# A change to a kernel

A Trainium2 kernel in raw Bass for eight cores. Each change is traced through the code before it is run; then its result is given, and at the end why.

## The inputs

From the reference program:

~~~python
kernel_name = 'mk_adj_preln_d1_adj_r2_b5b278'
_drawn_inputs = setup_inputs
def setup_inputs(seed: int=0):
    np.random.seed(seed)
    _w = jnp.asarray
    def _rec_inputs():
        import jax
        import jax.numpy as jnp
        _gk = jax.random.key(seed)
        x = -0.0001538 + 1 * jax.random.normal(jax.random.fold_in(_gk, 1), (8, 1024, 384), jnp.float32)
        _a = jax.random.bernoulli(jax.random.fold_in(_gk, 2), 0.00195312, (8, 1024, 1024))
        _af = _a.astype(jnp.float32)
        _af = _af * jax.random.uniform(jax.random.fold_in(_gk, 3), (8, 1024, 1024), jnp.float32, 0.05, 0.999992)
        adj = _af
        return (x, adj)
    x, adj = _rec_inputs()
    def _L0_gnn_setup():
        import jax, jax.numpy as jnp
        import numpy as np
        B, N, D, H = (8, 512, 384, 12)
        HD = D // H
        def _split_heads(x):
            b, n, _ = x.shape
            return x.reshape(b, n, H, HD).transpose(0, 2, 1, 3)
        key = jax.random.key(seed)
        ks = jax.random.split(key, 10)
        input_graph = jax.random.normal(ks[0], (B, N, D), dtype=jnp.float32)
        u = jax.random.uniform(ks[1], (B, N, N), dtype=jnp.float32)
        keep = jax.random.uniform(ks[2], (B, N, N)) < 0.15
        adj = jnp.where(keep, u, 0.0)
        s = 1.0 / np.sqrt(D)
        Wq = jax.random.normal(ks[3], (D, D), dtype=jnp.float32) * s
        bq = jnp.zeros((D,), dtype=jnp.float32)
        Wk = jax.random.normal(ks[4], (D, D), dtype=jnp.float32) * s
        bk = jnp.zeros((D,), dtype=jnp.float32)
        Wv = jax.random.normal(ks[5], (D, D), dtype=jnp.float32) * s
        bv = jnp.zeros((D,), dtype=jnp.float32)
        beta = jnp.asarray(0.1, dtype=jnp.float32)
        return {'input_graph': input_graph, 'adj': adj, 'Wq': Wq, 'bq': bq, 'Wk': Wk, 'bk': bk, 'Wv': Wv, 'bv': bv, 'beta': beta}
    _L0_gnn_all = _L0_gnn_setup()
    _L0_gnn_in = {k: v for k, v in _L0_gnn_all.items() if k in ('Wq', 'bq', 'Wk', 'bk', 'Wv', 'bv', 'beta')}
    del _L0_gnn_all
    return {'x': x, 'adj': adj, 'L0_gnn_Wq': _L0_gnn_in['Wq'], 'L0_gnn_bq': _L0_gnn_in['bq'], 'L0_gnn_Wk': _L0_gnn_in['Wk'], 'L0_gnn_bk': _L0_gnn_in['bk'], 'L0_gnn_Wv': _L0_gnn_in['Wv'], 'L0_gnn_bv': _L0_gnn_in['bv'], 'L0_gnn_beta': _L0_gnn_in['beta']}
def setup_inputs(seed=0):
    import zlib
    import numpy as np
    out = dict(_drawn_inputs(seed))
    spreads = {'L0_gnn_bq': (0.0, 0.776), 'L0_gnn_bk': (0.0, 0.8), 'L0_gnn_bv': (0.0, 0.1)}
    factors = {}
    for name, (base, spread) in spreads.items():
        noise = np.random.default_rng([zlib.crc32(name.encode()), seed]).standard_normal(out[name].shape)
        drawn = base * np.exp(spread * noise) if base else spread * noise
        out[name] = jnp.asarray(drawn.astype(out[name].dtype))
    for name, factor in factors.items():
        out[name] = (out[name] * factor).astype(out[name].dtype)
    return out
~~~

## The kernel

This version passes the check below. Parts that the changes do not touch are left out, as marked.

~~~python
import math
from contextlib import ExitStack
import concourse.bass as bass
from concourse import mybir
B, N, D, H = 8, 1024, 384, 12
HD = D // H
P = 128
NT = N // P
KC = D // P
GH = P // HD
NG = H // GH
CW = 512
NHALF = N // CW
TPH = CW // P
EPS = 1e-5
SCALE = 1.0 / math.sqrt(HD)
MASKED = 9.0e15
BIG = 3.0e38
TERMS = ((0, 0), (1, 0), (0, 1))
SK = len(TERMS) * HD
PAIR = 2
PAIRS = NT // PAIR
S_SLOTS = 2
P_SLOTS = 4
T_SLOTS = 2 * GH
UNITS = H * NT
PAIR_UNITS = PAIR * H
GROUP_UNITS = PAIR * GH
GROUPS = UNITS // GROUP_UNITS
BLOCKS = 2 * KC * NHALF
K_BLOCKS = KC * NHALF
LAST_UNITS = UNITS - GROUP_UNITS
ROUND = 4
ROUNDS = UNITS // ROUND
WEIGH_FROM = 3
T_BANKS = 3
K0, K1, Q0, Q1 = range(4)
BLOCK_ORDER = ((K0, 0), (Q0, 0), (K0, 1), (Q0, 1), (K1, 0), (K1, 1), (K0, 2), (K1, 2), (Q0, 2),
               (Q1, 0), (Q1, 1), (Q1, 2))
FIRST_OF_HALF1 = BLOCK_ORDER.index((K1, 0))
TURN_DURING = BLOCK_ORDER.index((Q0, 1))
LOW_LAST = (0, 2, 1)
FIRST_TILES = 2
W_PIECES = ((0, 1), (1, KC))
ADD_FROM = (0, 1, 2, 4, 5, GROUPS - 1)
LATE_V = 2
EARLY_BLOCKS = BLOCKS - KC
STD_TILES = ((0, 2), (2, TPH), (TPH, NT))
WARM_UP = 12
WARM_AFTER = 2
X_TILES = ((0, 2), (2, TPH), (TPH, NT))
DMA = 16
STACKED = DMA * len(TERMS)
DVE_MASKS = 2
def piece(c):
    return 0 if c == 0 else 1
def unit(u):
    pair, r = divmod(u, PAIR_UNITS)
    h, s = divmod(r, PAIR)
    if u >= LAST_UNITS:
        s, j = divmod(u - LAST_UNITS, GH)
        h = H - GH + j
    return PAIR * pair + s, h, s
def turned_to(u):
    t, h, s = unit(u)
    return (t // PAIR * H + h) % T_SLOTS, s
def visit(q):
    w = q - WEIGH_FROM
    return divmod(w, 2) if 0 <= w < 2 * (GROUPS - 1) else None
def finished(q):
    n, half = divmod(q - WEIGH_FROM, 2)
    return n if half == 1 and 0 <= n < GROUPS - 1 else None
def turned_order():
    order = []
    def turn(u, half):
        if 0 <= u < UNITS:
            order.append((u, half))
# ... lines 78 to 94 left out
    banks, last, here = {}, {}, {}
# ... lines 96 to 100 left out
T_BANK, T_BEFORE = turned_order()
def gnn_layer_kernel(nc, x, adj, Wq, bq, Wk, bk, Wv, bv, beta, out):
    fp32, f32r = mybir.dt.float32, mybir.dt.float32r
    ALU, ACT = mybir.AluOpType, mybir.ActivationFunctionType
    x_t, out_t, adj_t_rows = (a.rearrange("(p t) d -> p t d", t=NT) for a in (x, out, adj))
    ctx = ExitStack()
    with ctx:
        def sb(name, shape, where=ctx):
            return where.enter_context(nc.sbuf_tensor(name, shape, fp32))
        def bank(name, banks=1):
            return ctx.enter_context(nc.psum_tensor(name, [P, banks, CW], fp32))
        def sem(name):
            return ctx.enter_context(nc.semaphore(name))
        ident = sb("ident", [P, P])
        b_k, nbq = (sb(n, [P, KC]) for n in ("b_k", "nbq"))
        b_rows = sb("b_rows", [2 * KC, P])
        b_v = sb("b_v", [P, D])
# ... lines 118 to 132 left out
        ks = sb("ks", [SK, H, N])
        with ExitStack() as early:
            w_raw = [sb(f"w_raw{i}", [P, KC, D], early) for i in range(3)]
        qs = sb("qs", [SK, H, CW])
        with ExitStack() as early:
            wk = sb("wk", [P, 2, KC, D], early)
            k_stage = [sb("k_stage0", [P, 2, N], early)]
            hT0 = sb("hT0", [P, 2, KC, TPH, P], early)
            wv = sb("wv", [P, 2, KC, D], early)
            k_stage += [sb("k_stage1", [P, 2, N], early)]
            sb("unused", [P, CW], early)
            hT1 = sb("hT1", [P, 2, KC, TPH, P], early)
            wq = sb("wq", [P, 2, KC, D], early)
            k_stage += [sb("k_stage2", [P, 2, N], early)]
        q_stage = xb[:].rearrange("p t d -> p (t d)").rearrange("p (c s n) -> p c s n", s=2, c=KC)
        with ExitStack() as units:
            prob = [sb(f"prob{i}", [P, N], units) for i in range(P_SLOTS)]
            pT = [sb(f"pT{i}", [P, NT, PAIR, P], units) for i in range(T_SLOTS)]
        pT = pT[:4] + pT[-1:] + pT[4:-1]
        def stage(s, c, part):
            return k_stage[c][:, part, CW * s:CW * (s + 1)] if s < Q0 else q_stage[:, c, part]
        def by_key(a):
            return a[:].rearrange("p (k t) -> p t k", t=NT)
        def by_tile(a):
            return a[:].rearrange("p (t k) -> p t k", t=NT)
        def h_half(part, i, half):
            return (hT0, hT1)[half][:, part, i]
        def h_tile(part, t):
            return (hT0, hT1)[t // TPH][:, part, :, t % TPH]
        ps_s = bank("ps_s", 2 * S_SLOTS)
        ps_t = [bank(f"ps_t{i}") for i in range(T_BANKS)]
        ps_o = bank("ps_o")
        ps_h = (*ps_t, ps_o)
        ps_v = (ps_o, ps_t[2])
        def kq_bank(m):
            return ps_s[:, m % 4] if m < EARLY_BLOCKS else ps_o[:, 0]
        x_ld = [sem(f"x_ld{i}") for i in range(len(X_TILES))]
# ... lines 170 to 183 left out
        wv_hi, wv_lo = sem("wv_hi"), sem("wv_lo")
        kq_mm = sem("kq_mm")
        kq_hi, kq_lo = sem("kq_hi"), sem("kq_lo")
        st_k = [[sem(f"st_k{c}{j}") for j in range(GH)] for c in range(KC)]
        st_q0 = [[sem(f"st_q0{c}{j}") for j in range(GH)] for c in range(KC)]
        st_q1 = [sem(f"st_q1{j}") for j in range(GH)]
        v_mm, v_ev = sem("v_mm"), sem("v_ev")
        v_copied, v_biased = sem("v_copied"), sem("v_biased")
# ... lines 192 to 211 left out
        block = ctx.enter_context(nc.Block())
        def stack_q0(queue, c, j):
            for g, (_, b) in enumerate(TERMS):
                queue.dma_start(qs[HD * g:HD * (g + 1), GH * c + j, :],
                                stage(Q0, c, b)[HD * j:HD * (j + 1)]).then_inc(st_q0[c][j], DMA)
        @block.sync
        def _(sp):
            def load_x(i):
                tiles = slice(*X_TILES[i])
                sp.dma_start(xb[:, tiles, :], x_t[:, tiles, :]).then_inc(x_ld[i], DMA)
            def load_w(i, src, ld):
                sp.dma_start(w_raw[i][:], src.rearrange("(p c) n -> p c n", c=KC)).then_inc(ld, DMA)
            load_x(0)
            load_x(1)
            load_w(0, Wk, wk_ld)
            load_w(1, Wq, wq_ld)
            for i, src in enumerate((bk, bq)):
                sp.dma_start(b_rows[KC * i:KC * (i + 1), :], src.rearrange("(c p) -> c p", p=P)).then_inc(b_ld, DMA)
            load_x(2)
            load_w(2, Wv, wv_ld)
            sp.dma_start(nbeta[:], beta.rearrange("(o n) -> o n", o=1).to_broadcast([P, 1])).then_inc(beta_ld, DMA)
            for t in range(DVE_MASKS):
                sp.dma_start(adj_early[t][:], adj_t_rows[:, t, :]).then_inc(adj_early_ld, DMA)
            sp.dma_start(b_v[:], bv.rearrange("(o n) -> o n", o=1).to_broadcast([P, D])).then_inc(bv_ld, DMA)
            def stack_k(c, j):
                for g, (a, _) in enumerate(TERMS):
                    sp.dma_start(ks[HD * g:HD * (g + 1), GH * c + j, :],
                                 k_stage[c][HD * j:HD * (j + 1), a]).then_inc(st_k[c][j], DMA)
            for c in range(KC):
                sp.wait_ge(kq_lo, BLOCK_ORDER.index((K1, c)) + 1)
                for j in range(GH):
                    stack_k(c, j)
            sp.wait_ge(kq_lo, BLOCK_ORDER.index((Q0, KC - 1)) + 1)
            for j in range(GH):
                stack_q0(sp, KC - 1, j)
            def stack_q1(j):
                for g, (_, b) in enumerate(TERMS):
                    sp.dma_start(qs[HD * g:HD * (g + 1), j::GH, :],
                                 q_stage[HD * j:HD * (j + 1), :, b]).then_inc(st_q1[j], DMA)
            def rows(a, pair):
                return a[:, PAIR * pair:PAIR * (pair + 1), :]
            for pair in range(PAIRS):
                if pair >= 1:
                    sp.wait_ge(out_st, DMA * pair)
                sp.dma_start(x_res[:], rows(x_t, pair)).then_inc(xr_ld, DMA)
                if pair == 1:
                    for j in range(GH):
                        sp.wait_ge(qk_done, PAIR_UNITS * pair + PAIR * (H - GH + j + 1))
                        if j == 0:
                            sp.wait_ge(kq_lo, BLOCKS)
                        stack_q1(j)
                if pair == PAIRS - 1:
                    sp.wait_ge(res_done, GROUPS - 1)
                    sp.dma_start(rows(out_t, pair)[:, :, 0:D - P], x_res[:, :, 0:D - P]).then_inc(out_st, DMA)
                    for s in range(PAIR):
                        sp.wait_ge(last_res_done, s + 1)
                        sp.dma_start(rows(out_t, pair)[:, s, D - P:D], x_res[:, s, D - P:D]).then_inc(out_st, DMA)
                else:
                    sp.wait_ge(res_done, NG * (pair + 1))
                    sp.dma_start(rows(out_t, pair), x_res[:]).then_inc(out_st, DMA)
            sp.wait_ge(out_st, DMA * (PAIRS + PAIR))
        @block.gpsimd
        def _(pool):
# ... lines 275 to 279 left out
            def load_adj(t):
                pool.dma_start(adj_t[:], adj_t_rows[:, t, :]).then_inc(adj_ld, DMA)
            def invert_std(i):
                part = slice(*STD_TILES[i])
                pool.wait_ge(ve_done, i + 1)
                nc.gpsimd.tensor_tensor(rstd[:, part], veps[:, part], expo[:, part], ALU.pow).then_inc(rstd_done, 1)
# ... lines 286 to 288 left out
            for c in range(KC):
                pool.wait_ge(wk_hi, piece(c) + 1)
                cols = slice(P * c, P * (c + 1))
                nc.gpsimd.tensor_tensor(wk[:, 1, :, cols].bitcast(f32r), w_raw[0][:, :, cols], wk[:, 0, :, cols],
                                        ALU.subtract).then_inc(wk_lo, 1)
            invert_std(2)
            load_adj(DVE_MASKS)
            for c in range(KC - 1):
                pool.wait_ge(kq_lo, BLOCK_ORDER.index((Q0, c)) + 1)
                if c == 0:
                    pool.wait_ge(wk_lo, KC)
                    pool.wait_ge(wq_lo, KC)
                else:
                    pool.wait_ge(wv_lo, 1)
                for j in range(GH):
                    stack_q0(pool, c, j)
            def add_x(n):
                pair, g = divmod(n, NG)
                pool.wait_ge(o_done, n + 1)
                pool.wait_ge(xr_ld, DMA * (pair + 1))
                cols = x_res[:, :, P * g:P * (g + 1)]
                nc.gpsimd.tensor_tensor(cols, o_sb[n % 2][:], cols, ALU.add).then_inc(res_done, 1)
            def finish_late():
                pool.wait_ge(bv_ld, DMA)
                for t in range(NT - LATE_V, NT):
                    pool.wait_ge(v_copied, t - (NT - LATE_V) + 1)
                    nc.gpsimd.tensor_tensor(v[:, t, :], v[:, t, :], b_v[:], ALU.add).then_inc(v_biased, 1)
            pool.wait_ge(m_done, DVE_MASKS)
            for t in range(DVE_MASKS, NT):
                m = mask[t % (2 * PAIR)]
                pool.wait_ge(adj_ld, DMA * (t - DVE_MASKS + 1))
                if t >= 2 * PAIR:
                    pool.wait_ge(max_done, PAIR_UNITS * (t // PAIR - 1))
                nc.gpsimd.tensor_scalar(by_tile(m), by_key(adj_t), 0.0, MASKED, ALU.is_le, ALU.mult).then_inc(m_part, 1)
                pool.wait_ge(m_part, 2 * (t - DVE_MASKS) + 1)
                nc.gpsimd.tensor_scalar(adj_t[:], adj_t[:], nbeta[:, 0:1], None, ALU.mult).then_inc(m_part, 1)
                pool.wait_ge(m_part, 2 * (t - DVE_MASKS) + 2)
                nc.gpsimd.tensor_tensor(by_tile(m), by_tile(m), by_key(adj_t), ALU.add).then_inc(m_done, 1)
                if t + 1 < NT:
                    pool.wait_ge(m_done, t + 1)
                    load_adj(t + 1)
                if t == DVE_MASKS:
# ... lines 331 to 335 left out
        def _(act):
            def split_wk(n):
                cols = slice(P * W_PIECES[n][0], P * W_PIECES[n][1])
                act.wait_ge(wk_ld, DMA)
                nc.scalar.copy(wk[:, 0, :, cols].bitcast(f32r), w_raw[0][:, :, cols]).then_inc(wk_hi, 1)
            def split_wq(n):
                cols = slice(P * W_PIECES[n][0], P * W_PIECES[n][1])
                act.wait_ge(wq_ld, DMA)
                nc.scalar.activation(wq[:, 0, :, cols].bitcast(f32r), w_raw[1][:, :, cols], ACT.Copy,
                                     scale=-SCALE).then_inc(wq_hi, 1)
            def split_h(t):
                act.wait_ge(ht_mm, t + 1)
                nc.scalar.activation(h_tile(0, t).bitcast(f32r),
                                     ps_h[t % 4][:, 0, 0:D].rearrange("p (c n) -> p c n", c=KC),
                                     ACT.Relu).then_inc(h_hi, 1)
            def stage_high(m):
                s, c = BLOCK_ORDER[m]
                act.wait_ge(kq_mm, m + 1)
                if m == 0:
                    act.wait_ge(b_moved, 2)
                if s == Q1:
                    for j in range(GH):
                        act.wait_ge(st_q0[c][j], STACKED)
                nc.scalar.activation(stage(s, c, 0).bitcast(f32r), kq_bank(m), ACT.Identity,
                                     bias=(b_k if s < Q0 else nbq)[:, c:c + 1]).then_inc(kq_hi, 1)
            split_h(0)
            split_h(1)
# ... lines 363 to 371 left out
            for t in range(TPH, NT):
                split_h(t)
            act.wait_ge(wv_ld, DMA)
            nc.scalar.copy(wv[:, 0].bitcast(f32r), w_raw[2][:]).then_inc(wv_hi, 1)
            for m in range(3, EARLY_BLOCKS):
                stage_high(m)
            def copy_v(t):
                act.wait_ge(v_mm, t + 1)
                nc.scalar.copy(v[:, t, :], ps_v[t % 2][:, 0, 0:D]).then_inc(v_copied, 1)
            def exponentials(u):
                t, h, s = unit(u)
                pair = t // PAIR
                act.wait_ge(max_done, u + 1)
                if u % PAIR_UNITS == 0 and pair >= 2:
                    act.wait_ge(ri_done, NG * (pair - 1))
                p = prob[u % P_SLOTS]
                nc.scalar.activation(p[:], p[:], ACT.Exp, bias=nmax[pair % 2][:, s, h:h + 1], scale=-1.0,
                                     accum_out=rsum[pair % 2][:, s, h:h + 1]).then_inc(exp_done, 1)
            def move_pt(u, half):
                act.wait_ge(t_done[half], u + 1)
                if u >= 2 * GROUP_UNITS:
                    act.wait_ge(pv_done, u // GROUP_UNITS - 1)
                if u in (4, 8):
                    for j in range(GH):
                        act.wait_ge(st_k[u // 4][j], STACKED)
                slot, s = turned_to(u)
                nc.scalar.copy(pT[slot][:, TPH * half:TPH * (half + 1), s],
                               ps_t[T_BANK[u, half]][:, 0].rearrange("p (k n) -> p k n", k=TPH)).then_inc(pt_moved[half], 1)
            def move_o(n):
                act.wait_ge(pv_done, n + 1)
                if n >= 2:
                    act.wait_ge(ot_done, n - 1)
                nc.scalar.copy(oT[n % 2][:], ps_o[:, 0, 0:PAIR * P].rearrange("p (s n) -> p s n", s=PAIR)).then_inc(o_moved, 1)
            def move_last_o(s):
                act.wait_ge(last_pv_done, s + 1)
                if s == 0:
                    act.wait_ge(ot_done, GROUPS - 2)
                nc.scalar.copy(oT[(GROUPS - 1) % 2][:, s], ps_s[:, s, 0:P]).then_inc(last_o_moved, 1)
            def move(u):
                if u >= 0:
                    move_pt(u, 1)
            for q in range(ROUNDS):
                u = ROUND * q
                exponentials(u)
                n = finished(q)
                if n is not None:
                    move_o(n)
                if q == 0:
                    copy_v(NT - LATE_V)
                exponentials(u + 1)
                if q == 0:
                    copy_v(NT - 1)
                if q < WEIGH_FROM:
                    stage_high(EARLY_BLOCKS + q)
                move(u - 2)
                move(u - 1)
                move(u)
                exponentials(u + 2)
                move(u + 1)
                exponentials(u + 3)
            move(UNITS - 2)
            move_o(GROUPS - 2)
            move_last_o(0)
            move(UNITS - 1)
            move_last_o(1)
        @block.vector
        def _(dve):
            def statistics(t):
                for i, (first, _) in enumerate(X_TILES):
                    if t == first:
                        dve.wait_ge(x_ld[i], DMA)
                nc.vector.bn_stats(stats[:, t, :], xb[:, t, :]).then_inc(bn_done, 1)
            def moments(i):
                tiles, part = range(*STD_TILES[i]), slice(*STD_TILES[i])
                for t in tiles:
                    dve.wait_ge(bn_done, t + 1)
                    nc.vector.bn_aggr(mv[:, t, :], stats[:, t, :]).then_inc(mv_done, 1)
                dve.wait_ge(mv_done, part.stop)
                nc.vector.tensor_scalar(veps[:, part], mv[:, part, 1], EPS, None, ALU.add).then_inc(ve_done, 1)
            def normalise(t):
                for i, (first, _) in enumerate(STD_TILES):
                    if t == first:
                        dve.wait_ge(rstd_done, i + 1)
                nc.vector.tensor_scalar(xb[:, t, :], xb[:, t, :], mv[:, t, 0:1], rstd[:, t:t + 1],
                                        ALU.subtract, ALU.mult).then_inc(xn_done, 1)
            def split_h(t):
                dve.wait_ge(h_hi, t + 1)
                nc.vector.scalar_tensor_tensor(h_tile(1, t).bitcast(f32r),
                                               ps_h[t % 4][:, 0, 0:D].rearrange("p (c n) -> p c n", c=KC), 0.0,
                                               h_tile(0, t), ALU.max, ALU.subtract).then_inc(h_lo, 1)
            def stage_low(m):
                s, c = BLOCK_ORDER[m]
                dve.wait_ge(kq_hi, m + 1)
                nc.vector.scalar_tensor_tensor(stage(s, c, 1).bitcast(f32r), kq_bank(m),
                                               (b_k if s < Q0 else nbq)[:, c:c + 1], stage(s, c, 0),
                                               ALU.add, ALU.subtract).then_inc(kq_lo, 1)
            def split_wq(c):
                cols = slice(P * c, P * (c + 1))
                dve.wait_ge(wq_hi, piece(c) + 1)
                nc.vector.scalar_tensor_tensor(wq[:, 1, :, cols].bitcast(f32r), w_raw[1][:, :, cols], -SCALE,
                                               wq[:, 0, :, cols], ALU.mult, ALU.subtract).then_inc(wq_lo, 1)
            def move_v(t):
                dve.wait_ge(v_mm, t + 1)
                nc.vector.tensor_tensor(v[:, t, :], ps_v[t % 2][:, 0, 0:D], b_v[:], ALU.add).then_inc(v_ev, 1)
            def make_mask(t):
                if t == 0:
                    dve.wait_ge(adj_early_ld, DMA * DVE_MASKS)
                nc.vector.tensor_scalar(by_tile(mask[t]), by_key(adj_early[t]), 0.0, MASKED, ALU.is_le, ALU.mult).then_inc(m_set, 1)
                dve.wait_ge(m_set, t + 1)
                nc.vector.scalar_tensor_tensor(by_tile(mask[t]), by_key(adj_early[t]), nbeta[:, 0:1], by_tile(mask[t]),
                                               ALU.mult, ALU.add).then_inc(m_done, 1)
            for i in range(2):
                for t in range(*STD_TILES[i]):
# ... lines 485 to 490 left out
            dve.wait_ge(b_mm, 1)
            nc.vector.tensor_copy(b_k[:], ps_s[:, 3, 0:KC]).then_inc(b_moved, 1)
            nc.vector.tensor_scalar(nbq[:], ps_s[:, 3, KC:2 * KC], -SCALE, None, ALU.mult).then_inc(b_moved, 1)
            split_wq(0)
            for t in range(TPH, NT):
                statistics(t)
            moments(2)
            split_wq(1)
            stage_low(0)
            for t in range(TPH, NT):
                normalise(t)
            stage_low(1)
            for t in range(TPH, NT):
                split_h(t)
            stage_low(2)
            stage_low(3)
            split_wq(2)
            stage_low(4)
            dve.wait_ge(wv_hi, 1)
            nc.vector.tensor_tensor(wv[:, 1].bitcast(f32r), w_raw[2][:], wv[:, 0], ALU.subtract).then_inc(wv_lo, 1)
            dve.wait_ge(beta_ld, DMA)
            nc.vector.tensor_scalar(nbeta[:], nbeta[:], -1.0, None, ALU.mult).then_inc(c_neg, 1)
            dve.wait_ge(c_neg, 1)
            for m in range(5, EARLY_BLOCKS):
                if m - 5 < DVE_MASKS:
                    make_mask(m - 5)
                stage_low(m)
            dve.wait_ge(bv_ld, DMA)
            for t in range(NT - LATE_V):
                move_v(t)
            def masked_max(u):
                t, h, s = unit(u)
                dve.wait_ge(qk_done, u + 1)
                if u >= P_SLOTS:
                    dve.wait_ge(t_done[1], u - P_SLOTS + 1)
                if h == 0:
                    dve.wait_ge(m_done, t + 1)
                b = 2 * (u % S_SLOTS)
                nc.vector.tensor_tensor_reduce(
                    out=prob[u % P_SLOTS][:], in0=ps_s[:, b:b + 2, :],
                    in1=mask[t % (2 * PAIR)][:].rearrange("p (a n) -> p a n", a=2), scale=1.0, scalar=BIG,
                    op0=ALU.add, op1=ALU.min, accum_out=nmax[t // PAIR % 2][:, s, h:h + 1]).then_inc(max_done, 1)
            def move_pt(u, half):
                dve.wait_ge(t_done[half], u + 1)
                if u >= 2 * GROUP_UNITS:
                    dve.wait_ge(pv_done, u // GROUP_UNITS - 1)
                if u in (4, 8):
                    for j in range(GH):
                        dve.wait_ge(st_k[u // 4][j], STACKED)
                slot, s = turned_to(u)
                nc.vector.tensor_copy(pT[slot][:, TPH * half:TPH * (half + 1), s],
                                      ps_t[T_BANK[u, half]][:, 0].rearrange("p (k n) -> p k n", k=TPH)).then_inc(pt_moved[half], 1)
            def invert_sums(n):
                pair, g = divmod(n, NG)
                dve.wait_ge(exp_done, GROUP_UNITS * (n + 1))
                if n >= 2:
                    dve.wait_ge(o_done, n - 1)
                nc.vector.reciprocal(rinv[n % 2][:], rsum[pair % 2][:, :, GH * g:GH * (g + 1)]).then_inc(ri_done, 1)
            def divide(n):
                dve.wait_ge(ri_done, n + 1)
                dve.wait_ge(ot_done, n + 1)
                if n >= 2:
                    dve.wait_ge(res_done, n - 1)
                nc.vector.tensor_tensor(o_sb[n % 2][:].rearrange("p s (h d) -> p (s h) d", h=GH),
                                        ps_t[T_BANK[n, "o"]][:, 0, 0:PAIR * P].rearrange("p (h d) -> p h d", d=HD),
                                        rinv[n % 2][:].rearrange("p s h -> p (s h)").unsqueeze(2).to_broadcast([P, PAIR * GH, HD]),
                                        ALU.mult).then_inc(o_done, 1)
            def invert_last_sums(s):
                dve.wait_ge(exp_done, LAST_UNITS + GH * (s + 1))
                if s == 0:
                    dve.wait_ge(o_done, GROUPS - 2)
                nc.vector.reciprocal(rinv[(GROUPS - 1) % 2][:, s], rsum[(PAIRS - 1) % 2][:, s, H - GH:H]).then_inc(last_ri_done, 1)
            def divide_last(s):
                dve.wait_ge(last_ri_done, s + 1)
                dve.wait_ge(last_ot_done, s + 1)
                if s == 0:
                    dve.wait_ge(res_done, GROUPS - 2)
                nc.vector.tensor_tensor(o_sb[(GROUPS - 1) % 2][:, s].rearrange("p (h d) -> p h d", h=GH),
                                        ps_s[:, 2 + s, 0:P].rearrange("p (h d) -> p h d", d=HD),
                                        rinv[(GROUPS - 1) % 2][:, s].unsqueeze(2).to_broadcast([P, GH, HD]),
                                        ALU.mult).then_inc(last_o_done, 1)
            def add_last_x(s):
                dve.wait_ge(last_o_done, s + 1)
                if s == 0:
                    dve.wait_ge(xr_ld, DMA * PAIRS)
                cols = x_res[:, s, D - P:D]
                nc.vector.tensor_tensor(cols, o_sb[(GROUPS - 1) % 2][:, s], cols, ALU.add).then_inc(last_res_done, 1)
            def move(u):
                if u >= 0:
                    move_pt(u, 0)
            for q in range(ROUNDS):
# ... lines 582 to 585 left out
                move(u - 1)
                masked_max(u + 2)
                move(u)
                if q < WEIGH_FROM:
                    stage_low(EARLY_BLOCKS + q)
                masked_max(u + 3)
                move(u + 1)
                n = finished(q)
# ... lines 594 to 606 left out
        def _(pe):
            pe.wait_ge(c_set, 3)
            def warm(times):
                for _ in range(times):
                    nc.tensor.matmul(ps_s[:, 1, 0:P], ident[:], ident[:], start=True, stop=True)
            def turn_h(t):
                pe.wait_ge(xn_done, t + 1)
                if t >= 4:
                    pe.wait_ge(h_lo, t - 3)
                for c in range(KC):
                    last = nc.tensor.transpose(ps_h[t % 4][:, 0, P * c:P * (c + 1)],
                                               xb[:, t, :].rearrange("p (n c) -> p c n", c=KC)[:, c], ident[:])
                last.then_inc(ht_mm, 1)
            def order_of_terms(m):
                return LOW_LAST if m < FIRST_OF_HALF1 else tuple(range(len(TERMS)))
            def project_kq(m, n):
                s, c = BLOCK_ORDER[m]
                half, w = s % 2, (wk if s < Q0 else wq)
                a, b = TERMS[n]
                terms = order_of_terms(m)
                if n == 0:
                    if m == EARLY_BLOCKS:
                        pe.wait_ge(v_copied, 1)
                    elif m > EARLY_BLOCKS:
                        pe.wait_ge(kq_lo, m)
                    elif m >= 4:
                        pe.wait_ge(kq_lo, m - 3)
                    if m == 3:
                        pe.wait_ge(b_moved, 2)
                if m == FIRST_OF_HALF1:
                    pe.wait_ge(h_lo if b else h_hi, NT)
                if s == K0:
                    pe.wait_ge(wk_lo if a else wk_hi, c + 1 if a else piece(c) + 1)
                if s == Q0:
                    pe.wait_ge(wq_lo if a else wq_hi, c + 1 if a else piece(c) + 1)
                for i in range(KC):
                    last = nc.tensor.matmul(kq_bank(m), w[:, a, i, P * c:P * (c + 1)].bitcast(f32r),
                                            h_half(b, i, half).bitcast(f32r),
                                            start=(n == i == 0), stop=(n == terms[-1] and i == KC - 1))
                if n == terms[-1]:
                    last.then_inc(kq_mm, 1)
            def project_first(n, tiles):
                a, b = TERMS[n]
                pe.wait_ge(wk_lo if a else wk_hi, 1)
                pe.wait_ge(h_lo if b else h_hi, tiles.stop)
                for i in range(KC):
                    last = nc.tensor.matmul(ps_s[:, 0, P * tiles.start:P * tiles.stop], wk[:, a, i, 0:P].bitcast(f32r),
                                            hT0[:, b, i, tiles.start:tiles.stop].bitcast(f32r),
                                            start=(n == i == 0), stop=(n == LOW_LAST[-1] and i == KC - 1))
                if n == LOW_LAST[-1] and tiles.stop == TPH:
                    last.then_inc(kq_mm, 1)
            def turn_biases():
                pe.wait_ge(b_ld, 2 * DMA)
                nc.tensor.transpose(ps_s[:, 3, 0:2 * KC], b_rows[:], ident[0:2 * KC, 0:2 * KC]).then_inc(b_mm, 1)
            def project_v(t):
                if t == 0:
                    pe.wait_ge(wv_lo, 1)
                if t >= 2:
                    pe.wait_ge(v_ev, t - 1)
                for n, (a, b) in enumerate(TERMS):
                    for i in range(KC):
                        last = nc.tensor.matmul(ps_v[t % 2][:, 0, 0:D], h_tile(a, t)[:, i].bitcast(f32r),
                                                wv[:, b, i].bitcast(f32r),
                                                start=(n == i == 0), stop=(n == len(TERMS) - 1 and i == KC - 1))
                last.then_inc(v_mm, 1)
            def scores(u):
                t, h, s = unit(u)
                if u == 0:
                    for j in range(GH):
                        pe.wait_ge(st_k[0][j], STACKED)
                if t == 0:
                    pe.wait_ge(st_k[h // GH][h % GH], STACKED)
                    pe.wait_ge(st_q0[h // GH][h % GH], STACKED)
                if t == TPH and h < GH:
                    pe.wait_ge(st_q1[h], STACKED)
                if u == 0:
                    pe.wait_ge(kq_lo, EARLY_BLOCKS)
                if u >= S_SLOTS:
                    pe.wait_ge(max_done, u - S_SLOTS + 1)
                for k in range(NHALF):
                    last = nc.tensor.matmul(ps_s[:, 2 * (u % S_SLOTS) + k],
                                            qs[:, h, P * (t % TPH):P * (t % TPH + 1)].bitcast(f32r),
                                            ks[:, h, CW * k:CW * (k + 1)].bitcast(f32r), start=True, stop=True)
                last.then_inc(qk_done, 1)
            def wait_bank(turned):
                last = T_BEFORE[turned]
                if last is None:
                    if T_BANK[turned] == 2:
                        pe.wait_ge(v_copied, LATE_V)
                elif last[1] == "o":
                    pe.wait_ge(o_done, last[0] + 1)
                else:
                    pe.wait_ge(pt_moved[last[1]], last[0] + 1)
            def turn_probs(u, half):
                if half == 0:
                    pe.wait_ge(exp_done, u + 1)
                wait_bank((u, half))
                for k in range(TPH):
                    cols = slice(CW * half + P * k, CW * half + P * (k + 1))
                    last = nc.tensor.transpose(ps_t[T_BANK[u, half]][:, 0, P * k:P * (k + 1)], prob[u % P_SLOTS][:, cols], ident[:])
                last.then_inc(t_done[half], 1)
            def weigh_values(n, half):
                g = n % NG
                pe.wait_ge(pt_moved[half], GROUP_UNITS * (n + 1))
                if half == 0:
                    if n >= 1:
                        pe.wait_ge(o_moved, n)
                    else:
                        pe.wait_ge(kq_lo, BLOCKS)
                        pe.wait_ge(v_ev, NT - LATE_V)
                        pe.wait_ge(v_biased, LATE_V)
                for k in range(TPH * half, TPH * (half + 1)):
                    for j in range(GH):
                        h = GH * g + j
                        last = nc.tensor.matmul(ps_o[HD * j:HD * (j + 1), 0, 0:PAIR * P], v[:, k, HD * h:HD * (h + 1)],
                                                pT[(GH * n + j) % T_SLOTS][:, k], start=(k == 0), stop=(k == NT - 1))
                if half == 1:
                    last.then_inc(pv_done, 1)
            def weigh_last_values(s):
                pe.wait_ge(max_done, UNITS - 1)
# ... lines 727 to 734 left out
            def turn_last_output(s):
                pe.wait_ge(last_o_moved, s + 1)
                pe.wait_ge(max_done, UNITS)
                nc.tensor.transpose(ps_s[:, 2 + s, 0:P], oT[(GROUPS - 1) % 2][:, s], ident[:]).then_inc(last_ot_done, 1)
            def turn_output(n):
                pe.wait_ge(o_moved, n + 1)
                wait_bank((n, "o"))
                for s in range(PAIR):
                    last = nc.tensor.transpose(ps_t[T_BANK[n, "o"]][:, 0, P * s:P * (s + 1)], oT[n % 2][:, s], ident[:])
                last.then_inc(ot_done, 1)
# ... lines 745 to 759 left out
                    if m == TURN_DURING and i < 2:
                        for t in (TPH + 2 * i, TPH + 2 * i + 1):
                            turn_h(t)
            for t in range(NT - LATE_V - 1):
                project_v(t)
            scores(0)
            project_v(NT - LATE_V - 1)
            scores(1)
            project_v(NT - LATE_V)
            def turn(u, half):
                if u >= 0:
                    turn_probs(u, half)
            for q in range(ROUNDS):
                u = ROUND * q
                if q > 0:
                    scores(u)
                turn(u - 3, 0)
                turn(u - 3, 1)
                n = finished(q - 1)
                if n is not None:
                    turn_output(n)
                if q > 0:
                    scores(u + 1)
                else:
                    scores(2)
                    project_v(NT - 1)
                    scores(3)
                if q < WEIGH_FROM:
                    for n in range(len(TERMS)):
                        project_kq(EARLY_BLOCKS + q, n)
                else:
                    weigh_values(*visit(q))
                turn(u - 2, 0)
                turn(u - 1, 0)
                turn(u - 2, 1)
                if q > 0:
                    scores(u + 2)
                turn(u - 1, 1)
                turn(u, 0)
                if q > 0:
                    scores(u + 3)
                turn(u, 1)
            turn(UNITS - 3, 0)
            turn(UNITS - 3, 1)
# ... lines 804 to 813 left out
BATCHED = ("x", "adj")
SHARED = ("L0_gnn_Wq", "L0_gnn_bq", "L0_gnn_Wk", "L0_gnn_bk", "L0_gnn_Wv", "L0_gnn_bv", "L0_gnn_beta")
def kernel(**inputs):
# ... lines 817 to 821 left out
    for name in BATCHED + SHARED:
# ... lines 823 to 826 left out
        args.append(nc.dram_tensor(f"in_{name}", one.shape, mybir.dt.from_np(one.dtype), kind="ExternalInput").ap())
    args.append(nc.dram_tensor("out", (N, D), mybir.dt.float32, kind="ExternalOutput").ap())
# ... lines 829 to 832 left out
~~~

## The check

Each version is built for the chip and then run in the instruction-level simulator with its race detector on. The run must end, and the outputs must be finite and agree with the reference within bounds. A version can fail by a data race, a semaphore race, a deadlock, NaN or inf, wrong values, a read of memory that it has not written, or a refusal by the build. The simulator fills memory that was never written with NaN and refuses most reads of bytes that still belong to an earlier tile. The race detector takes semaphore waits and drains, with what follows from them, as order. Queue order serves between TensorE's matmuls and transposes, except in the row-tile case below; on another engine it does not order a compute instruction's write after an earlier compute instruction's read, whatever the distance. It also counts as data races, when nothing orders them, two engines on one PSUM bank and 32-partition quadrant, reads included; two matmuls from different row tiles of one tiling mode into one bank and quadrant; and two Pool instructions in which different Q7 cores both read or both write the same 16 partitions, the cores being counted from each operand's start partition. A wait on an engine's compute instruction covers its earlier compute instructions. Most reads of SBUF or PSUM bytes last written under another tensor's name are refused, padding included.

## Change 1, to the kernel above

~~~diff
--- before.py
+++ after.py
@@ -43,10 +43,12 @@
 FIRST_TILES = 2
 W_PIECES = ((0, 1), (1, KC))
 ADD_FROM = (0, 1, 2, 4, 5, GROUPS - 1)
-LATE_V = 2
+LATE_V = 3
+FIRST_LATE = NT - LATE_V
 EARLY_BLOCKS = BLOCKS - KC
 STD_TILES = ((0, 2), (2, TPH), (TPH, NT))
 WARM_UP = 12
+LATE_AT = ((1, 3), (0, 1), (0, 1))
 WARM_AFTER = 2
 X_TILES = ((0, 2), (2, TPH), (TPH, NT))
 DMA = 16
@@ -136,19 +138,16 @@
         qs = sb("qs", [SK, H, CW])
         with ExitStack() as early:
             wk = sb("wk", [P, 2, KC, D], early)
-            k_stage = [sb("k_stage0", [P, 2, N], early)]
             hT0 = sb("hT0", [P, 2, KC, TPH, P], early)
-            wv = sb("wv", [P, 2, KC, D], early)
-            k_stage += [sb("k_stage1", [P, 2, N], early)]
-            sb("unused", [P, CW], early)
+            k_stage = [sb(f"k_stage{c}", [P, 2, N], early) for c in range(KC)]
+            sb("unused", [P, 2 * D], early)
             hT1 = sb("hT1", [P, 2, KC, TPH, P], early)
             wq = sb("wq", [P, 2, KC, D], early)
-            k_stage += [sb("k_stage2", [P, 2, N], early)]
+            wv = sb("wv", [P, 2, KC, D], early)
         q_stage = xb[:].rearrange("p t d -> p (t d)").rearrange("p (c s n) -> p c s n", s=2, c=KC)
         with ExitStack() as units:
             prob = [sb(f"prob{i}", [P, N], units) for i in range(P_SLOTS)]
             pT = [sb(f"pT{i}", [P, NT, PAIR, P], units) for i in range(T_SLOTS)]
-        pT = pT[:4] + pT[-1:] + pT[4:-1]
         def stage(s, c, part):
             return k_stage[c][:, part, CW * s:CW * (s + 1)] if s < Q0 else q_stage[:, c, part]
         def by_key(a):
@@ -163,7 +162,8 @@
         ps_t = [bank(f"ps_t{i}") for i in range(T_BANKS)]
         ps_o = bank("ps_o")
         ps_h = (*ps_t, ps_o)
-        ps_v = (ps_o, ps_t[2])
+        def v_bank(t):
+            return ps_t[2][:, 0, 0:D] if t % 2 and t <= FIRST_LATE else ps_o[:, 0, 0:D]
         def kq_bank(m):
             return ps_s[:, m % 4] if m < EARLY_BLOCKS else ps_o[:, 0]
         x_ld = [sem(f"x_ld{i}") for i in range(len(X_TILES))]
@@ -184,6 +184,7 @@
         wv_hi, wv_lo = sem("wv_hi"), sem("wv_lo")
         kq_mm = sem("kq_mm")
         kq_hi, kq_lo = sem("kq_hi"), sem("kq_lo")
+        late_full, late_hi, late_lo = sem("late_full"), sem("late_hi"), sem("late_lo")
         st_k = [[sem(f"st_k{c}{j}") for j in range(GH)] for c in range(KC)]
         st_q0 = [[sem(f"st_q0{c}{j}") for j in range(GH)] for c in range(KC)]
         st_q1 = [sem(f"st_q1{j}") for j in range(GH)]
@@ -214,6 +215,10 @@
             for g, (_, b) in enumerate(TERMS):
                 queue.dma_start(qs[HD * g:HD * (g + 1), GH * c + j, :],
                                 stage(Q0, c, b)[HD * j:HD * (j + 1)]).then_inc(st_q0[c][j], DMA)
+        def stack_k(queue, c, j):
+            for g, (a, _) in enumerate(TERMS):
+                queue.dma_start(ks[HD * g:HD * (g + 1), GH * c + j, :],
+                                k_stage[c][HD * j:HD * (j + 1), a]).then_inc(st_k[c][j], DMA)
         @block.sync
         def _(sp):
             def load_x(i):
@@ -233,14 +238,10 @@
             for t in range(DVE_MASKS):
                 sp.dma_start(adj_early[t][:], adj_t_rows[:, t, :]).then_inc(adj_early_ld, DMA)
             sp.dma_start(b_v[:], bv.rearrange("(o n) -> o n", o=1).to_broadcast([P, D])).then_inc(bv_ld, DMA)
-            def stack_k(c, j):
-                for g, (a, _) in enumerate(TERMS):
-                    sp.dma_start(ks[HD * g:HD * (g + 1), GH * c + j, :],
-                                 k_stage[c][HD * j:HD * (j + 1), a]).then_inc(st_k[c][j], DMA)
-            for c in range(KC):
+            for c in range(KC - 1):
                 sp.wait_ge(kq_lo, BLOCK_ORDER.index((K1, c)) + 1)
                 for j in range(GH):
-                    stack_k(c, j)
+                    stack_k(sp, c, j)
             sp.wait_ge(kq_lo, BLOCK_ORDER.index((Q0, KC - 1)) + 1)
             for j in range(GH):
                 stack_q0(sp, KC - 1, j)
@@ -258,7 +259,7 @@
                     for j in range(GH):
                         sp.wait_ge(qk_done, PAIR_UNITS * pair + PAIR * (H - GH + j + 1))
                         if j == 0:
-                            sp.wait_ge(kq_lo, BLOCKS)
+                            sp.wait_ge(late_lo, KC)
                         stack_q1(j)
                 if pair == PAIRS - 1:
                     sp.wait_ge(res_done, GROUPS - 1)
@@ -302,6 +303,9 @@
                     pool.wait_ge(wv_lo, 1)
                 for j in range(GH):
                     stack_q0(pool, c, j)
+            pool.wait_ge(kq_lo, BLOCK_ORDER.index((K1, KC - 1)) + 1)
+            for j in range(GH):
+                stack_k(pool, KC - 1, j)
             def add_x(n):
                 pair, g = divmod(n, NG)
                 pool.wait_ge(o_done, n + 1)
@@ -310,9 +314,15 @@
                 nc.gpsimd.tensor_tensor(cols, o_sb[n % 2][:], cols, ALU.add).then_inc(res_done, 1)
             def finish_late():
                 pool.wait_ge(bv_ld, DMA)
-                for t in range(NT - LATE_V, NT):
-                    pool.wait_ge(v_copied, t - (NT - LATE_V) + 1)
+                for i in range(LATE_V):
+                    t, c = FIRST_LATE + i, BLOCK_ORDER[EARLY_BLOCKS + i][1]
+                    pool.wait_ge(v_copied, i + 1)
                     nc.gpsimd.tensor_tensor(v[:, t, :], v[:, t, :], b_v[:], ALU.add).then_inc(v_biased, 1)
+                    pool.wait_ge(late_full, i + 1)
+                    high, low = stage(Q1, c, 0), stage(Q1, c, 1)
+                    nc.gpsimd.tensor_copy(high.bitcast(f32r), low).then_inc(late_hi, 1)
+                    pool.wait_ge(late_hi, i + 1)
+                    nc.gpsimd.tensor_tensor(low.bitcast(f32r), low, high, ALU.subtract).then_inc(late_lo, 1)
             pool.wait_ge(m_done, DVE_MASKS)
             for t in range(DVE_MASKS, NT):
                 m = mask[t % (2 * PAIR)]
@@ -353,9 +363,6 @@
                 act.wait_ge(kq_mm, m + 1)
                 if m == 0:
                     act.wait_ge(b_moved, 2)
-                if s == Q1:
-                    for j in range(GH):
-                        act.wait_ge(st_q0[c][j], STACKED)
                 nc.scalar.activation(stage(s, c, 0).bitcast(f32r), kq_bank(m), ACT.Identity,
                                      bias=(b_k if s < Q0 else nbq)[:, c:c + 1]).then_inc(kq_hi, 1)
             split_h(0)
@@ -377,7 +384,14 @@
                 stage_high(m)
             def copy_v(t):
                 act.wait_ge(v_mm, t + 1)
-                nc.scalar.copy(v[:, t, :], ps_v[t % 2][:, 0, 0:D]).then_inc(v_copied, 1)
+                nc.scalar.copy(v[:, t, :], v_bank(t)).then_inc(v_copied, 1)
+            def stage_full(m):
+                s, c = BLOCK_ORDER[m]
+                act.wait_ge(kq_mm, m + 1)
+                for j in range(GH):
+                    act.wait_ge(st_q0[c][j], STACKED)
+                nc.scalar.activation(stage(s, c, 1), kq_bank(m), ACT.Identity,
+                                     bias=nbq[:, c:c + 1]).then_inc(late_full, 1)
             def exponentials(u):
                 t, h, s = unit(u)
                 pair = t // PAIR
@@ -391,9 +405,9 @@
                 act.wait_ge(t_done[half], u + 1)
                 if u >= 2 * GROUP_UNITS:
                     act.wait_ge(pv_done, u // GROUP_UNITS - 1)
-                if u in (4, 8):
+                if u in (2, 4):
                     for j in range(GH):
-                        act.wait_ge(st_k[u // 4][j], STACKED)
+                        act.wait_ge(st_k[u // 2][j], STACKED)
                 slot, s = turned_to(u)
                 nc.scalar.copy(pT[slot][:, TPH * half:TPH * (half + 1), s],
                                ps_t[T_BANK[u, half]][:, 0].rearrange("p (k n) -> p k n", k=TPH)).then_inc(pt_moved[half], 1)
@@ -416,19 +430,25 @@
                 n = finished(q)
                 if n is not None:
                     move_o(n)
-                if q == 0:
-                    copy_v(NT - LATE_V)
+                if q < LATE_V and LATE_AT[q][0] == 0:
+                    copy_v(FIRST_LATE + q)
                 exponentials(u + 1)
-                if q == 0:
-                    copy_v(NT - 1)
-                if q < WEIGH_FROM:
-                    stage_high(EARLY_BLOCKS + q)
+                if q < LATE_V and LATE_AT[q][0] == 1:
+                    copy_v(FIRST_LATE + q)
+                if q < WEIGH_FROM and LATE_AT[q][1] == 1:
+                    stage_full(EARLY_BLOCKS + q)
                 move(u - 2)
                 move(u - 1)
                 move(u)
                 exponentials(u + 2)
+                if q < LATE_V and LATE_AT[q][0] == 2:
+                    copy_v(FIRST_LATE + q)
+                if q < WEIGH_FROM and LATE_AT[q][1] == 2:
+                    stage_full(EARLY_BLOCKS + q)
                 move(u + 1)
                 exponentials(u + 3)
+                if q < WEIGH_FROM and LATE_AT[q][1] == 3:
+                    stage_full(EARLY_BLOCKS + q)
             move(UNITS - 2)
             move_o(GROUPS - 2)
             move_last_o(0)
@@ -472,7 +492,7 @@
                                                wq[:, 0, :, cols], ALU.mult, ALU.subtract).then_inc(wq_lo, 1)
             def move_v(t):
                 dve.wait_ge(v_mm, t + 1)
-                nc.vector.tensor_tensor(v[:, t, :], ps_v[t % 2][:, 0, 0:D], b_v[:], ALU.add).then_inc(v_ev, 1)
+                nc.vector.tensor_tensor(v[:, t, :], v_bank(t), b_v[:], ALU.add).then_inc(v_ev, 1)
             def make_mask(t):
                 if t == 0:
                     dve.wait_ge(adj_early_ld, DMA * DVE_MASKS)
@@ -496,6 +516,7 @@
                 statistics(t)
             moments(2)
             split_wq(1)
+            split_wq(2)
             stage_low(0)
             for t in range(TPH, NT):
                 normalise(t)
@@ -504,7 +525,6 @@
                 split_h(t)
             stage_low(2)
             stage_low(3)
-            split_wq(2)
             stage_low(4)
             dve.wait_ge(wv_hi, 1)
             nc.vector.tensor_tensor(wv[:, 1].bitcast(f32r), w_raw[2][:], wv[:, 0], ALU.subtract).then_inc(wv_lo, 1)
@@ -516,7 +536,7 @@
                     make_mask(m - 5)
                 stage_low(m)
             dve.wait_ge(bv_ld, DMA)
-            for t in range(NT - LATE_V):
+            for t in range(FIRST_LATE):
                 move_v(t)
             def masked_max(u):
                 t, h, s = unit(u)
@@ -534,9 +554,9 @@
                 dve.wait_ge(t_done[half], u + 1)
                 if u >= 2 * GROUP_UNITS:
                     dve.wait_ge(pv_done, u // GROUP_UNITS - 1)
-                if u in (4, 8):
+                if u in (2, 4):
                     for j in range(GH):
-                        dve.wait_ge(st_k[u // 4][j], STACKED)
+                        dve.wait_ge(st_k[u // 2][j], STACKED)
                 slot, s = turned_to(u)
                 nc.vector.tensor_copy(pT[slot][:, TPH * half:TPH * (half + 1), s],
                                       ps_t[T_BANK[u, half]][:, 0].rearrange("p (k n) -> p k n", k=TPH)).then_inc(pt_moved[half], 1)
@@ -586,8 +606,6 @@
                 move(u - 1)
                 masked_max(u + 2)
                 move(u)
-                if q < WEIGH_FROM:
-                    stage_low(EARLY_BLOCKS + q)
                 masked_max(u + 3)
                 move(u + 1)
                 n = finished(q)
@@ -626,9 +644,9 @@
                 terms = order_of_terms(m)
                 if n == 0:
                     if m == EARLY_BLOCKS:
-                        pe.wait_ge(v_copied, 1)
+                        pe.wait_ge(v_ev, FIRST_LATE)
                     elif m > EARLY_BLOCKS:
-                        pe.wait_ge(kq_lo, m)
+                        pe.wait_ge(v_copied, m - EARLY_BLOCKS + 1)
                     elif m >= 4:
                         pe.wait_ge(kq_lo, m - 3)
                     if m == 3:
@@ -661,11 +679,13 @@
             def project_v(t):
                 if t == 0:
                     pe.wait_ge(wv_lo, 1)
-                if t >= 2:
+                if 2 <= t <= FIRST_LATE:
                     pe.wait_ge(v_ev, t - 1)
+                elif t > FIRST_LATE:
+                    pe.wait_ge(late_full, t - FIRST_LATE)
                 for n, (a, b) in enumerate(TERMS):
                     for i in range(KC):
-                        last = nc.tensor.matmul(ps_v[t % 2][:, 0, 0:D], h_tile(a, t)[:, i].bitcast(f32r),
+                        last = nc.tensor.matmul(v_bank(t), h_tile(a, t)[:, i].bitcast(f32r),
                                                 wv[:, b, i].bitcast(f32r),
                                                 start=(n == i == 0), stop=(n == len(TERMS) - 1 and i == KC - 1))
                 last.then_inc(v_mm, 1)
@@ -692,7 +712,7 @@
                 last = T_BEFORE[turned]
                 if last is None:
                     if T_BANK[turned] == 2:
-                        pe.wait_ge(v_copied, LATE_V)
+                        pe.wait_ge(v_copied, 1)
                 elif last[1] == "o":
                     pe.wait_ge(o_done, last[0] + 1)
                 else:
@@ -712,8 +732,8 @@
                     if n >= 1:
                         pe.wait_ge(o_moved, n)
                     else:
-                        pe.wait_ge(kq_lo, BLOCKS)
-                        pe.wait_ge(v_ev, NT - LATE_V)
+                        pe.wait_ge(late_full, KC)
+                        pe.wait_ge(v_ev, FIRST_LATE)
                         pe.wait_ge(v_biased, LATE_V)
                 for k in range(TPH * half, TPH * (half + 1)):
                     for j in range(GH):
@@ -760,44 +780,45 @@
                     if m == TURN_DURING and i < 2:
                         for t in (TPH + 2 * i, TPH + 2 * i + 1):
                             turn_h(t)
-            for t in range(NT - LATE_V - 1):
+            for t in range(FIRST_LATE - 1):
                 project_v(t)
             scores(0)
-            project_v(NT - LATE_V - 1)
             scores(1)
-            project_v(NT - LATE_V)
+            project_v(FIRST_LATE - 1)
+            def project_late(q):
+                for n in range(len(TERMS)):
+                    project_kq(EARLY_BLOCKS + q, n)
             def turn(u, half):
                 if u >= 0:
                     turn_probs(u, half)
-            for q in range(ROUNDS):
+            scores(2)
+            project_v(FIRST_LATE)
+            scores(3)
+            turn(0, 0)
+            turn(0, 1)
+            project_late(0)
+            for q in range(1, ROUNDS):
                 u = ROUND * q
-                if q > 0:
-                    scores(u)
+                scores(u)
                 turn(u - 3, 0)
                 turn(u - 3, 1)
                 n = finished(q - 1)
                 if n is not None:
                     turn_output(n)
-                if q > 0:
-                    scores(u + 1)
-                else:
-                    scores(2)
-                    project_v(NT - 1)
-                    scores(3)
+                if q < LATE_V:
+                    project_v(FIRST_LATE + q)
+                scores(u + 1)
                 if q < WEIGH_FROM:
-                    for n in range(len(TERMS)):
-                        project_kq(EARLY_BLOCKS + q, n)
+                    project_late(q)
                 else:
                     weigh_values(*visit(q))
                 turn(u - 2, 0)
                 turn(u - 1, 0)
                 turn(u - 2, 1)
-                if q > 0:
-                    scores(u + 2)
+                scores(u + 2)
                 turn(u - 1, 1)
                 turn(u, 0)
-                if q > 0:
-                    scores(u + 3)
+                scores(u + 3)
                 turn(u, 1)
             turn(UNITS - 3, 0)
             turn(UNITS - 3, 1)
~~~

### Trace

1. Hunks in order.
 - Constants: `LATE_V` 2→3, `FIRST_LATE` = 5, `LATE_AT`.
 - SBUF overlay: order of wk, hT0, k_stage, "unused", hT1, wq, wv; the `pT` permutation goes.
 - `v_bank(t)` replaces `ps_v`; it names ps_t[2] or ps_o.
 - Semaphores late_full, late_hi, late_lo.
 - `stack_k` takes a queue; c=2 moves from SP to Pool.
 - SP `stack_q1` waits `late_lo`.
 - Pool `finish_late` adds bias for three v tiles and splits the Q1 stage into high and low.
 - ACT: `stage_full`, positions by `LATE_AT`, move waits at u in (2, 4).
 - DVE: `split_wq(2)` earlier, late `stage_low` gone, `move_v` over 5 tiles, same move waits.
 - PE: waits of `project_kq`, `project_v`, `wait_bank`, `weigh_values`; a peeled round 0.

2. Layout, in bytes per partition from the overlay's base. wk 0–9216, hT0 –21504, k_stage0 –29696, k_stage1 –37888, k_stage2 –46080, unused –49152, hT1 –61440, wq –70656, wv –79872. The units view is prob0–3 to 16384, then eight pT of 8192 to 81920. That larger end is the same as before, so space does not grow.

3. Do prob writes hit live data? prob0–2 cover wk, and prob2–3 cover hT0 up to 16384. `masked_max(u)` waits `qk_done, u + 1`. PE issues `project_v` for t=0..3, the last readers of hT0, before `scores(0)`, and every K block before that. A wait on a PE instruction covers the earlier ones. The DVE's own reads of hT0 in `split_h` reach PE through `h_lo`, then come back through `qk_done`. Those bytes are free.

4. pT0 (16384–24576) covers hT0's tail and the start of k_stage0. `scores(0)` waits all four `st_k[0][j]` at 48, and the moves follow `t_done`. pT1 (24576–32768) reaches k_stage1 at 29696; slot 1 is first written at u=2, where both engines wait `st_k[u // 2]` = `st_k[1]`. pT2 (32768–40960) reaches k_stage2 at 37888; u=4 waits `st_k[2]`. pT3 (to 49152) is u=6, after that wait on each engine. The changed (2, 4) match the slots.

5. pT4 begins hT1 at 49152, written at u=8. The last hT1, wq and wv reads are `project_v(7)` and `project_late(2)`, both at q=2. PE issues `turn(8, 0)` after them in that round, so `t_done` at 9 covers them. Slots 5 to 7 come later. In the old code slots were permuted; here plain order agrees with the new layout.

6. PSUM for v. Banks by t: 0 ps_o, 1 ps_t[2], 2 ps_o, 3 ps_t[2], 4 ps_o, 5 ps_t[2], 6 and 7 ps_o. `project_v(4)` waits v_ev 3 (tile 2 out); `project_v(5)` waits v_ev 4 (tile 3 out). `project_kq(9)` on ps_o waits `v_ev, FIRST_LATE` = 5, so tile 4 is out. `project_v(6)` waits late_full 1; block 10 waits v_copied 2 (tiles 5, 6); `project_v(7)` waits late_full 2; block 11 waits v_copied 3; `weigh_values(0)` waits late_full 3. Each write of ps_o follows the read before it, and no DVE read remains there in that stretch. The Trainium skill's PSUM page makes two engines on one bank and quadrant an error, reads included; these waits keep them apart.

7. Bank ps_t[2] passes from v to the turns: is `v_copied, 1` enough? Tile 5 is its last v user, and `copy_v(5)` makes the first increment. Yes. The assignment inside `turned_order` is partly left out, but the order of turns in PE is the same as before: round 0 only moves the late block after `turn(0, 1)`.

8. Could the new chain lock? Round 0: `scores(1)` needs no max; `project_v(4)` follows, which feeds `move_v(4)`, then the maxima. ACT runs exp 0, exp 1, `copy_v(5)`, move 0, exp 2, move 1, exp 3, `stage_full(9)`. Move 1 needs `turn(1, 1)`, in PE round 1 before `project_v(6)`, which is the instruction waiting late_full 1. exp 3 needs max 3, printed before DVE's move(1). No cycle.

9. Round 1: `project_late(1)` needs v_copied 2, thus `copy_v(6)`, placed after exp 4 by `LATE_AT[1][0] == 0`. exp 4 needs `masked_max(4)`, which must not sit behind DVE's move(2), since `turn(2, 0)` follows `project_late(1)`. The opening lines of DVE's round are left out, so that one order is not visible. `stage_full(10)` needs exp 5, and only `project_v(7)` in round 2 consumes it. Round 2: `copy_v(7)` needs exp 8, whose max needs t_done[1] at 5 and DVE past move(5); `turn(5, 0)` precedes `project_v(7)`. This closes, subject to the same unseen opening.

10. Does Pool's `finish_late` block masks needed meanwhile? It waits late_full 3, which rests on units up to 9. Those are tiles 0 and 1, whose masks DVE makes; a Pool mask is first needed at u=24. No circle, if the left-out call lines begin it right after t=2's mask.

11. Q1 stage bytes. `stage_full` writes the low part after `st_q0[c][j]` at 48 for all j, so the Q0 DMAs have read both parts. Pool waits late_full, writes high as f32r from low, waits late_hi, then subtracts in place. i=0..2 gives c=0..2 from `BLOCK_ORDER[9 + i]`. Operands are SBUF from partition 0, so Pool touches no PSUM and each core stays on its own partitions. The skill's GPSIMD page demands a wait between Pool instructions only for another core's partitions; one stands here anyway. Rounding on write to f32r is what the Pool's wk_lo subtraction already relies on. SP's `stack_q1` waits late_lo 3, after both parts.

12. kq_lo now ends at 9. Remaining printed waits: 8 (Pool), at most 9 (SP), 9 (`scores`), m − 3 in early blocks. The two waits at BLOCKS are replaced. No orphan is printed.

13. Pool's stacking of c=2 waits kq_lo 8, (K1, 2) at index 7; K0's block 2 is index 6, so k_stage2 is whole. `st_k[2]` is raised only by that queue, 48 per head. The first consumer is move u=4.

14. `split_wq(2)` earlier waits wq_hi 2, the same value that `split_wq(1)` just met. `wq_lo` still rises in order 0, 1, 2. qs over w_raw keeps `wk_lo, KC`, `wq_lo, KC` and `wv_lo, 1`.

15. v tiles: 0–4 by DVE under v_ev 5, 5–7 by ACT then Pool under v_biased 3. All eight are written before `weigh_values(0)`.

16. No fault is found. The riskiest new access is the reuse of ps_o by v tiles and Q1 blocks, closed by `pe.wait_ge(v_copied, m - EARLY_BLOCKS + 1)` and the `late_full` wait. The remaining doubt is the unseen start of DVE's round in step 9. The forecast is a pass.

Verdict before the run: it passes the check (chance of passing: 83 in 100).

### Result

The version passed the check.

## Why change 1 passed

A near version read memory that it had not written, or went out of bounds:

~~~text
RuntimeError: Attempt to read data for sbuf tensor wv (id: 43) accessed memory that's potentially conflicting with
  - pT1 (line 111, 
~~~

From that version to this one (the hunks that bear on the fault; 5 others are left out):

~~~diff
--- before.py
+++ after.py
@@ -139,17 +139,14 @@
         with ExitStack() as early:
             wk = sb("wk", [P, 2, KC, D], early)
-            k_stage = [sb("k_stage0", [P, 2, N], early)]
             hT0 = sb("hT0", [P, 2, KC, TPH, P], early)
-            wv = sb("wv", [P, 2, KC, D], early)
-            k_stage += [sb("k_stage1", [P, 2, N], early)]
-            sb("unused", [P, CW], early)
+            k_stage = [sb(f"k_stage{c}", [P, 2, N], early) for c in range(KC)]
+            sb("unused", [P, 2 * D], early)
             hT1 = sb("hT1", [P, 2, KC, TPH, P], early)
             wq = sb("wq", [P, 2, KC, D], early)
-            k_stage += [sb("k_stage2", [P, 2, N], early)]
+            wv = sb("wv", [P, 2, KC, D], early)
         q_stage = xb[:].rearrange("p t d -> p (t d)").rearrange("p (c s n) -> p c s n", s=2, c=KC)
         with ExitStack() as units:
             prob = [sb(f"prob{i}", [P, N], units) for i in range(P_SLOTS)]
             pT = [sb(f"pT{i}", [P, NT, PAIR, P], units) for i in range(T_SLOTS)]
-        pT = pT[:4] + pT[-1:] + pT[4:-1]
         def stage(s, c, part):
             return k_stage[c][:, part, CW * s:CW * (s + 1)] if s < Q0 else q_stage[:, c, part]
@@ -406,7 +406,7 @@
                 if u >= 2 * GROUP_UNITS:
                     act.wait_ge(pv_done, u // GROUP_UNITS - 1)
-                if u in (4, 8):
+                if u in (2, 4):
                     for j in range(GH):
-                        act.wait_ge(st_k[u // 4][j], STACKED)
+                        act.wait_ge(st_k[u // 2][j], STACKED)
                 slot, s = turned_to(u)
                 nc.scalar.copy(pT[slot][:, TPH * half:TPH * (half + 1), s],
@@ -555,7 +555,7 @@
                 if u >= 2 * GROUP_UNITS:
                     dve.wait_ge(pv_done, u // GROUP_UNITS - 1)
-                if u in (4, 8):
+                if u in (2, 4):
                     for j in range(GH):
-                        dve.wait_ge(st_k[u // 4][j], STACKED)
+                        dve.wait_ge(st_k[u // 2][j], STACKED)
                 slot, s = turned_to(u)
                 nc.vector.tensor_copy(pT[slot][:, TPH * half:TPH * (half + 1), s],
~~~

The easiest place to break was the life of `wv`. With `LATE_V = 3`, `project_v(FIRST_LATE + q)` runs tile 6 in round 1 and tile 7 in round 2, so PE reads `wv` until round 2.

In the near version `wv` lay at bytes 29696–38912 of the overlay. `pT1` is 24576–32768, slot 1, written from u = 2, and `turn(2, 0)` is issued in round 1. In the PE order printed for this version, `project_v(7)` would therefore read bytes already rewritten. The message names that pair, `wv` and `pT1`; that tile 7 is the reader is likely. The checker's rule decides: most reads of bytes last written under another tensor's name are refused, a matmul's read of `wv` among them.

Here `wv = sb("wv", [P, 2, KC, D], early)` stands last, at 70656–79872, under `pT6` and `pT7`. Slot 6 is first written at u = 12, slot 7 at u = 14. PE issues `turn(12, 0)` in round 3, after tile 7, and the moves wait `t_done`.

`k_stage1` and `k_stage2` now start at 29696 and 37888, in `pT1` and `pT2`, so the stacking waits sit at `u in (2, 4)`.

The kernel before the change kept `wv` at the old place safely: its `project_v(NT - 1)` ran in round 0, before `turn(2, 0)`.

The trace in hindsight. The forecast was right. Step 5 decided it: it puts the last `wv` read in `project_v(7)` at q = 2 and slots 5 to 7 later. Steps 2 and 4 give the offsets and waits, and they recount.

Step 9 is false in "only `project_v(7)` in round 2 consumes it": Pool's `pool.wait_ge(late_full, i + 1)` also waits for 2, at i = 1. Step 12's list leaves out Pool's waits on `kq_lo` at 2 and 4, both below 9. The verdict does not change.

Step 16 names ps_o as the riskiest access; the near run shows `wv` breaking, which step 5 had closed.

Steps 7, 9 and 10 rested on left-out lines: the bank assignment, the opening of the vector round and the call of `finish_late`. The pass settles those doubts for this build in the simulator; a chip was not run.

To carry over. When a change delays the last read of a buffer in an overlay, compare its byte range with each later tenant and check that the tenant's first write is ordered after the new last read; when buffers move, shift the units at which stacking waits stand.
